# A change to a kernel

A Trainium2 kernel in Tile. Each change is traced through the code before it is run; then its result is given, and at the end why.

## The inputs

From the reference program:

~~~python
kernel_name = 'mk_adaln_d2_jaxref_r8_c41b63'
~~~

The reference program's inputs, by name, type and shape:

~~~text
L0_attn_x: float32 [8, 512, 128]
L0_attn_Wq: float32 [128, 128]
L0_attn_bq: float32 [128]
L0_attn_Aq: float32 [8, 128]
L0_attn_Bq: float32 [128, 8]
L0_attn_Wk: float32 [128, 128]
L0_attn_bk: float32 [128]
L0_attn_Ak: float32 [8, 128]
L0_attn_Bk: float32 [128, 8]
L0_attn_Wv: float32 [128, 128]
L0_attn_bv: float32 [128]
L0_attn_Av: float32 [8, 128]
L0_attn_Bv: float32 [128, 8]
L0_attn_Wo: float32 [128, 128]
L0_attn_bo: float32 [128]
L0_attn_Ao: float32 [8, 128]
L0_attn_Bo: float32 [128, 8]
L0_ffn_w_router: float32 [8, 128]
L0_ffn_W1: float32 [8, 512, 128]
L0_ffn_b1: float32 [8, 512]
L0_ffn_W2: float32 [8, 128, 512]
L0_ffn_b2: float32 [8, 128]
L0_ffn_Ws1: float32 [512, 128]
L0_ffn_bs1: float32 [512]
L0_ffn_Ws2: float32 [128, 512]
L0_ffn_bs2: float32 [128]
L0_c: float32 [8, 128]
L0_wmod: float32 [128, 768]
L1_attn_conv_w: float32 [128, 1, 4]
L1_attn_conv_b: float32 [128]
L1_attn_Win: float32 [128, 80]
L1_attn_b_in: float32 [80]
L1_attn_Wout: float32 [16, 128]
L1_attn_b_out: float32 [128]
L1_attn_A_log: float32 [16]
L1_ffn_dw_kernel: float32 [128, 1, 3]
L1_ffn_dw_bias: float32 [128]
L1_ffn_pw_w: float32 [128, 128]
L1_ffn_pw_b: float32 [128]
L1_ffn_router_w: float32 [8, 128]
L1_ffn_router_b: float32 [8]
L1_ffn_expert_w: float32 [8, 128, 128]
L1_ffn_expert_b: float32 [8, 128]
L1_ffn_out_w: float32 [128, 128]
L1_ffn_out_b: float32 [128]
L1_ffn_norm_w: float32 [128]
L1_ffn_ff_down_w: float32 [32, 128]
L1_ffn_ff_down_b: float32 [32]
L1_ffn_ff_up_w: float32 [128, 32]
L1_ffn_ff_up_b: float32 [128]
L1_c: float32 [8, 128]
L1_wmod: float32 [128, 768]
~~~

## The kernel

This version passes the check below. Parts that the changes do not touch are left out, as marked.

~~~python
import math
from contextlib import ExitStack
import concourse.bass as bass
import concourse.tile as tile
from concourse import mybir
from concourse.masks import make_identity
from concourse._compat import with_exitstack
from concourse.bass import IndirectOffsetOnAxis
FP = mybir.dt.float32
I32 = mybir.dt.int32
U32 = mybir.dt.uint32
AF = mybir.ActivationFunctionType
ALU = mybir.AluOpType
AX = mybir.AxisListType
PSUM = bass.MemoryType.PSUM
B, S, D = 8, 512, 128
P = 128
NC4 = S // P
NT = B * NC4
NE, NF = 8, 4
HD = 8
QSCALE = 1.0 / math.sqrt(HD)
LORA_SCALE = 2.0
MOE_SCALE = 1.0 / math.sqrt(1.0 + 2.0 / 8.0)
A_EPS = 1e-4
BLK = 256
PB = (6, 2)
PC = tuple(n * NC4 for n in PB)
CAP = tuple(n * S for n in PB)
NBLK = tuple(2 * n * S // BLK + NE - 1 for n in PB)
def home(b):
    return (0, b) if b < PB[0] else (1, b - PB[0])
COLS = {}
# ... lines 34 to 41 left out
NCOLS = _n
class InOrder:
    def __init__(self, engine, pin):
        self.engine, self.pin = engine, pin
    def __getattr__(self, name):
        call = getattr(self.engine, name)
        return lambda *args, **kwargs: self.pin(call(*args, **kwargs))
@with_exitstack
def tile_adaln_two_blocks(
# ... lines 51 to 65 left out
    fdt: bass.AP,
    fut: bass.AP,
    fdb: bass.AP,
    out: bass.AP,
):
    nc = tc.nc
    pin = tc.keep_in_program_order
    V, A, G, Q = (InOrder(e, pin) for e in (nc.vector, nc.scalar, nc.gpsimd, nc.sync))
    T = nc.tensor
    const = ctx.enter_context(tc.tile_pool(name="const", bufs=1))
    stat = ctx.enter_context(tc.tile_pool(name="stat", bufs=4))
    def ct(shape, name):
        return const.tile(shape, FP, tag=name, name=name)
    pc = ct([P, NCOLS], "pc")
    Q.dma_start(out=pc, in_=pcols)
    xs = [ct([P, NC4, D], f"x{b}") for b in range(B)]
    def load_x(b):
        Q.dma_start(out=xs[b], in_=x_in[b].rearrange("(c p) d -> p c d", p=P))
    load_x(0)
    ident = ct([P, P], "ident")
# ... lines 86 to 92 left out
    l1w_sb = ct([P, 10, D], "l1w_sb")
    rb_sb = ct([P, NE], "rb_sb")
    fdt_sb = ct([P, 32], "fdt_sb")
    fut_sb = ct([32, D], "fut_sb")
    fdb_sb = ct([32, 1], "fdb_sb")
    def load_later():
        Q.dma_start(out=wrout_sb, in_=wrout)
        Q.dma_start(out=b2_sb[0:NE, :], in_=b2)
        c_bs2 = COLS["bs2"][0]
        Q.dma_start(out=b2_sb[NE : NE + 1, :], in_=pcols[:, c_bs2 : c_bs2 + 1].rearrange("p o -> o p"))
        Q.dma_start(out=ws1, in_=w1t[:, NE, :])
        Q.dma_start(out=ws2, in_=w2t[:, NE, :, :])
        Q.dma_start(out=win_sb, in_=win)
        Q.dma_start(out=ssm_sb, in_=ssm)
        Q.dma_start(out=l1w_sb, in_=l1w)
        Q.dma_start(out=rb_sb, in_=rb.partition_broadcast(P))
        Q.dma_start(out=fdt_sb, in_=fdt)
        Q.dma_start(out=fut_sb, in_=fut)
        Q.dma_start(out=fdb_sb, in_=fdb)
    def col(name, i=0, n=1):
        a = COLS[name][0] + i
        return pc[:, a : a + n]
# ... lines 115 to 120 left out
    before = ct([P, P], "before")
# ... lines 122 to 132 left out
    V.tensor_reduce(spare, heads[:, :, :, 0], AX.X, ALU.add)
    zero = ct([P, 1], "zero")
    V.memset(zero, 0.0)
    zeros = ct([P, P], "zeros")
    V.memset(zeros, 0.0)
    mpads = []
    for m in range(4):
        mp = ct([P, NC4, P], f"mpad{m}")
        G.memset(mp, 0.0)
        mpads.append(mp)
    wqk = ct([P, 4, D], "wqk")
    bqs = ct([P, 1], "bqs")
# ... lines 145 to 150 left out
    sb_rows = ct([P, B, D], "sb_rows")
    cb_rows = ct([P, B, D], "cb_rows")
    def new_stats(name):
        return ct([P, NT, 2], f"mv_{name}"), ct([P, NT], f"rstd_{name}")
    def stats(xap, mv, b):
        for c in range(NC4):
            st = stat.tile([P, 6], FP, tag="bnst", name="bnst")
            V.bn_stats(st, xap[:, c, :])
            V.bn_aggr(mv[:, b * NC4 + c, :], st)
    def modulate(dst, pt, mod, ks, kc, b):
        A.activation(
            dst,
            pt.rearrange("p c t -> p (c t)"),
            AF.Identity,
            bias=mod[:, ks, b : b + 1],
            scale=mod[:, kc, b : b + 1],
        )
    def folded(out, src):
# ... lines 169 to 172 left out
        while n > 1:
            n //= 2
            if n > 1:
                dst = stat.tile([P, NC4 * NE * n], FP, tag=f"fold{n}", name=f"fold{n}", bufs=1)[:, 0 : flat_n * n]
# ... lines 177 to 182 left out
    def ranks(p, pool, on):
# ... lines 184 to 186 left out
        gt = pool.tile(shape, FP, tag="rk_gt", name="rk_gt", bufs=1)
        eq = pool.tile(shape, FP, tag="rk_eq", name="rk_eq", bufs=1)
# ... lines 189 to 192 left out
        rk = pool.tile([P, NC4, NE], FP, tag="rk", name="rk")
# ... lines 194 to 198 left out
    def bc8(t):
        return t.unsqueeze(2).to_broadcast([P, NC4, NE])
    def root_begin(r, var, eps, scale=None, on=None):
        on = on or V
        v = stat.tile([P, NC4], FP, tag="var4", name="var4", bufs=8)
        if scale is None:
            on.tensor_scalar(v, var, eps, None, ALU.add)
        else:
            on.tensor_scalar(v, var, scale, eps, ALU.mult, ALU.add)
        G.tensor_tensor(r, v, mhalf, ALU.pow)
        return v
    def root_end(r, v, on=None):
        on = on or V
        if on is V:
            q = stat.tile([P, NC4], FP, tag="var4", name="q4", bufs=8)
            V.tensor_tensor(q, r, r, ALU.mult)
            V.scalar_tensor_tensor(q, q, -0.5, v, ALU.mult, ALU.mult)
            V.scalar_tensor_tensor(r, q, 1.5, r, ALU.add, ALU.mult)
        else:
            on.tensor_tensor(v, v, r, ALU.mult)
            on.tensor_tensor(v, v, r, ALU.mult)
            on.tensor_scalar(v, v, -0.5, 1.5, ALU.mult, ALU.add)
            on.tensor_tensor(r, r, v, ALU.mult)
    dram = ctx.enter_context(tc.tile_pool(name="rows", bufs=1, space=bass.MemoryType.DRAM))
    x_rows = [dram.tile([NE * CAP[h], D], FP, tag=f"x_rows{h}", name=f"x_rows{h}") for h in range(2)]
    y_rows = [dram.tile([NBLK[h] * BLK, D], FP, tag=f"y_rows{h}", name=f"y_rows{h}") for h in range(2)]
    g_rows = [dram.tile([NE, S], FP, tag=f"g_rows{b}", name=f"g_rows{b}") for b in range(B)]
    m_rows = [dram.tile([B, D], FP, tag=f"m_rows{k}", name=f"m_rows{k}") for k in range(9)]
    h_chan = [dram.tile([P, S], FP, tag=f"h_chan{b}", name=f"h_chan{b}") for b in range(B)]
    mv1, rs1 = new_stats("l0a")
    mv2, rs2 = new_stats("l0f")
    LEAD = 6
    STEPS = 4 * 4 * B
    ES = 28
    kp = ctx.enter_context(tc.tile_pool(name="kp", bufs=1, side="right"))
    route_cm = tc.tile_pool(name="fr", bufs=2, side="right")
    fr = route_cm.__enter__()
    with tc.tile_pool(name="at", bufs=2) as at, tc.tile_pool(name="sc", bufs=4, space=PSUM) as psc, tc.tile_pool(
        name="mx", bufs=2, space=PSUM
    ) as pmx:
        ate_cm = tc.tile_pool(name="ate", bufs=1)
        ate = ate_cm.__enter__()
        vaugs = []
        for i in range(2):
            va = ate.tile([P, NC4, 16, 32], FP, tag=f"vaug{i}", name=f"vaug{i}")
# ... lines 244 to 246 left out
        def pair(name):
            return pmx.tile([P, 2, S], FP, tag="mx", name=name)
        def bank(name):
            return psc.tile([P, NC4, P], FP, tag="sc", name=name)
        def flat(ps):
            return ps.rearrange("p c t -> p (c t)")
        def early(shape, name):
            return ate.tile([shape[0], S], FP, tag="es", name=name, bufs=ES)[:, 0 : shape[1]]
        wq_sb = early([P, S], "wq_sb")
        A.dma_start(out=wq_sb, in_=wqkvo.rearrange("p n d -> p (n d)"))
# ... lines 257 to 272 left out
        def silu_c():
            A.activation(sc_t, col("c0", 0, 16), AF.Silu)
# ... lines 275 to 289 left out
        def clamp(mod, scale):
            for k in (2, 5):
                g = mod[:, k, :]
                mag = stat.tile([P, B], FP, tag="mag", name="mag")
                V.scalar_tensor_tensor(mag, g, -1.0, g, ALU.mult, ALU.max)
                V.tensor_scalar(mag, mag, 0.25, None, ALU.max)
                V.tensor_scalar(g, g, 0.0, 2.0, ALU.is_ge, ALU.mult)
                V.scalar_tensor_tensor(g, g, -1.0, mag, ALU.add, ALU.mult)
            if scale is not None:
                V.tensor_scalar(mod[:, 5, :], mod[:, 5, :], scale, None, ALU.mult)
        def low_rank():
            pl = bank("plr")
            for n in range(4):
                q = slice(n * D, (n + 1) * D)
                pin(T.matmul(pl[:, n, :], lhsT=lora_sb[0][:, q], rhs=lora_sb[1][:, q], start=True, stop=True))
            V.scalar_tensor_tensor(
                wqk.rearrange("p n d -> p (n d)"), flat(pl), LORA_SCALE, wq_sb, ALU.mult, ALU.add
            )
            V.tensor_scalar(bqs, col("bq"), QSCALE, None, ALU.mult)
        gab = ct([P, B], "gab")
        def out_bias():
            pe = bank("pe0")
            pin(T.matmul(pe[:, 0, 0:1], lhsT=wqk[:, 3, :], rhs=col("bv"), start=True, stop=True))
            V.tensor_add(boe, pe[:, 0, 0:1], col("bo"))
            V.tensor_scalar(gab, mod0[:, 2, :], boe, None, ALU.mult)
        def mod_rows(src, n):
            pg = bank("prow")
            pin(T.matmul(pg[0:B, 0, :], lhsT=src, rhs=ident, start=True, stop=True))
            row = early([B, D], "mrow")
            A.copy(row, pg[0:B, 0, :])
            Q.dma_start(out=m_rows[n], in_=row)
        def mod_rows_in(dst, n):
            Q.dma_start(out=dst, in_=m_rows[n].partition_broadcast(P))
        batch, group, es_of, part_of = {}, {}, {}, {}
        def load_stats(b, c):
            st = stat.tile([P, 6], FP, tag="bnst", name="bnst")
            V.bn_stats(st, xs[b][:, c, :])
            V.bn_aggr(mv1[:, b * NC4 + c, :], st)
        def load_root(b, step=None):
            r = rs1[:, b * NC4 : (b + 1) * NC4]
            if step != 1:
                batch["root"] = root_begin(r, mv1[:, b * NC4 : (b + 1) * NC4, 1], 1e-5, on=V if b == 0 else G)
            if step != 0:
                root_end(r, batch.pop("root"), on=V if b == 0 else G)
        def keep_busy(n):
            ps = bank("idle")
            for _ in range(n):
                pin(T.matmul(ps[:, 0, :], lhsT=ident, rhs=ident, start=True, stop=True))
        def load_batch(b, step):
            if step == 0:
                xh = ate.tile([P, NC4, D], FP, tag="xh", name="xh")
# ... lines 341 to 348 left out
            else:
# ... lines 350 to 353 left out
                ht = ate.tile([P, S], FP, tag="ht", name="ht")
                modulate(ht, pt, mod0, 0, 1, b)
                batch[b]["ht"] = ht
        def project_batch(b, step):
            d = batch[b]
            if step == 0:
                d["ps"] = ps = pair("pqk")
                for n in range(2):
                    pin(T.matmul(ps[:, n, :], lhsT=wqk[:, n, :], rhs=d["ht"], start=True, stop=True))
                d["q"] = ate.tile([P, S], FP, tag="qf", name="qf", bufs=2)
                A.activation(d["q"], ps[:, 0, :], AF.Identity, bias=bqs, scale=QSCALE)
            else:
                d["k"] = ate.tile([P, S], FP, tag="kf", name="kf", bufs=2)
                A.activation(d["k"], d.pop("ps")[:, 1, :], AF.Identity, bias=col("bk"))
# ... lines 368 to 380 left out
        def split(g):
            b, m = g // 4, g % 4
            sp = (m + 1) % 4
            qt = ate.tile([P, S], FP, tag="qt", name="qt", bufs=3)
            kt = ate.tile([P, S], FP, tag="kt", name="kt", bufs=3)
            (V if g == 0 else G).tensor_scalar(qt, batch[b]["q"], mask[:, m : m + 1], zero, ALU.mult, ALU.add)
            G.tensor_scalar(kt, batch[b]["k"], mask[:, m : m + 1], spare[:, sp : sp + 1], ALU.mult, ALU.add)
            group[g] = (qt, kt)
# ... lines 389 to 423 left out
        def max_done(g):
            qt, _ = group[g]
            pt = bank("pmt")
            for c in range(NC4):
                pin(T.transpose(pt[:, c, :], mpads[g % 4][:, c, :], ident))
            V.scalar_tensor_tensor(qt, flat(pt), -1.0, qt, ALU.mult, ALU.add)
# ... lines 430 to 444 left out
        def exps(t, found):
            for j, ps in found:
                es = ate.tile([P, S], FP, tag="es", name="es", bufs=ES)
                A.activation(es, ps, AF.Exp)
                es_of[t, j] = es
        def weigh(g, qc):
# ... lines 451 to 464 left out
            if qc == 0:
                part_of[g] = at.tile([P, NC4, P], FP, tag="part", name="part")
            A.copy(part_of[g][:, qc, :], ps[:, 0, :])
        def normalise(g):
# ... lines 469 to 473 left out
            if m == 0:
                batch[b]["o"] = at.tile([P, NC4, D], FP, tag="o", name="o", bufs=1)
            p4 = pt.rearrange("p c (j r) -> p c j r", r=32)
            rd = stat.tile([P, NC4, 4], FP, tag="rd", name="rd")
# ... lines 478 to 480 left out
        def channels_back(b):
            o = batch[b]["o"]
            pt = bank("pot")
            for c in range(NC4):
                pin(T.transpose(pt[:, c, :], o[:, c, :], ident))
            ot = at.tile([P, S], FP, tag="ot", name="ot", bufs=1)
            A.copy(ot, flat(pt))
            wo = at.tile([P, D], FP, tag="wo", name="wo")
            G.tensor_tensor(wo, wqk[:, 3, :], ga_rows[:, b, :], ALU.mult)
            batch[b]["ot"], batch[b]["wo"] = ot, wo
        def out_proj(b):
            d = batch.pop(b)
            py = bank("py")
            for c in range(NC4):
                pin(T.matmul(py[:, c, :], lhsT=d["ot"][:, c * P : (c + 1) * P], rhs=d["wo"], start=True, stop=True))
            V.tensor_add(xs[b], xs[b], py)
        def out_stats(b, c):
            st = stat.tile([P, 6], FP, tag="bnst", name="bnst")
            V.bn_stats(st, xs[b][:, c, :])
            V.bn_aggr(mv2[:, b * NC4 + c, :], st)
        after = {}
        def at_slot(s, do):
            after.setdefault(s, []).append(do)
# ... lines 504 to 540 left out
        for h in range(2):
            def kept(shape, name, kind=FP):
                return kp.tile(shape, kind, tag=f"{name}{h}", name=f"{name}{h}")
# ... lines 544 to 560 left out
        def tokens(b, step):
            toks = half[home(b)[0]]["tok"]
            if step == 0:
                r4, m4 = rs2[:, b * NC4 : (b + 1) * NC4], mv2[:, b * NC4 : (b + 1) * NC4, :]
                root_end(r4, root_begin(r4, m4[:, :, 1], 1e-5, on=G), on=G)
                nm = chosen["nm"] = stat.tile([P, NC4], FP, tag="nm", name="nm")
                G.tensor_tensor(nm, m4[:, :, 0], r4, ALU.mult)
                G.tensor_scalar(nm, nm, -1.0, None, ALU.mult)
            elif step <= NC4:
                if step == 1:
                    toks[b] = fr.tile([P, NC4, D], FP, tag="tok", name="tok", bufs=3)
# ... lines 572 to 583 left out
        def turn(b):
            tok = half[home(b)[0]]["tok"][b]
            pt = bank("ptf")
            for c in range(NC4):
                pin(T.transpose(pt[:, c, :], tok[:, c, :], ident))
            hf = fr.tile([P, S], FP, tag="hf", name="hf", bufs=1)
            A.copy(hf, flat(pt))
            Q.dma_start(out=h_chan[b], in_=hf)
            half[home(b)[0]]["hf"] = hf
        def route(b):
            h, j = home(b)
            hh, i4 = half[h], slice(NC4 * j, NC4 * j + NC4)
            pl = bank("pl")
            for c in range(NC4):
                pin(
                    T.matmul(
                        pl[:, c, 0:NE], lhsT=hh["hf"][:, c * P : (c + 1) * P], rhs=wrout_sb[:, 0, :], start=True, stop=True
                    )
                )
            A.copy(hh["probs"][:, i4, :], pl[:, :, 0:NE])
        def choose(b, step):
# ... lines 605 to 607 left out
            if step == 0:
                mx = stat.tile([P, NC4], FP, tag="mx4", name="mx4")
# ... lines 610 to 613 left out
            elif step == 2:
                sm = stat.tile([P, NC4], FP, tag="sm4", name="sm4")
# ... lines 616 to 620 left out
            else:
                rk = chosen.pop("rk")
                sel = chosen[b] = fr.tile([P, NC4, NE], FP, tag="sel", name="sel")
# ... lines 624 to 628 left out
                tmp = fr.tile([P, 2, NC4, NE], FP, tag="tmp", name="tmp")
                G.tensor_tensor(tmp, which, pr.unsqueeze(1).to_broadcast([P, 2, NC4, NE]), ALU.mult)
                folded(hh["gates"][:, :, i4], tmp)
        def place(b, step):
            h, j = home(b)
            hh, i4 = half[h], slice(NC4 * j, NC4 * j + NC4)
            if step == 0:
# ... lines 636 to 640 left out
                cnt = fr.tile([P, 2, NC4 * NE], FP, tag="cnt", name="cnt")
                A.copy(cnt, ps[:, 0:2, 0 : NC4 * NE])
                chosen["cnt"] = cnt
            elif step == 1:
# ... lines 645 to 647 left out
                inc = chosen["inc"] = fr.tile([P, NE, NC4], FP, tag="inc", name="inc")
# ... lines 649 to 651 left out
            else:
                inc = chosen.pop("inc")
                tmp = fr.tile([P, 2, NC4, NE], FP, tag="tmp", name="tmp")
# ... lines 655 to 657 left out
                ux = chosen["ux", b] = fr.tile([P, 2, NC4], U32, tag="ux", name="ux")
                G.tensor_copy(ux, hh["xrows"][:, :, i4])
        def scatter(b, n):
            h, _ = home(b)
            c, k = n // 2, n % 2
            pin(
                nc.gpsimd.indirect_dma_start(
                    out=x_rows[h],
                    out_offset=IndirectOffsetOnAxis(ap=chosen["ux", b][:, k, c : c + 1], axis=0),
                    in_=half[h]["tok"][b][:, c, :],
                    in_offset=None,
                )
            )
        TABLE = 3 + NF
        blocks = {}
        def table(h, step):
            hh, n, j = half[h], NBLK[h], CAP[h] // BLK
            shape = [P, n, NE]
            def tt(m, name):
                return fr.tile([P, NBLK[0] * NE], FP, tag=name, name=name, bufs=1)[:, 0:m]
            if step == 0:
                own = stat.tile([P, NE], FP, tag="own", name="own")
                V.scalar_tensor_tensor(own, count[:, 0:NE], -float(CAP[h]), hh["next"], ALU.mult, ALU.add)
                cmp = tt(NE * j, "cmp").rearrange("p (e j) -> p e j", j=j)
                steps = stat.tile([P, CAP[0] // BLK], FP, tag="steps", name="steps")[:, 0:j]
# ... lines 683 to 689 left out
                ends = stat.tile([P, NE], FP, tag="ends", name="ends")
# ... lines 691 to 693 left out
                ahead = stat.tile([P, NE], FP, tag="ahead", name="ahead")
# ... lines 695 to 710 left out
                V.tensor_copy(hh["of"], of)
# ... lines 712 to 728 left out
        def rows_back(h):
            hh = half[h]
            shape = [P, 2, PC[h], NE]
            tmp = fr.tile([P, 2 * PC[0] * NE], FP, tag="tmph", name="tmph", bufs=1)[:, 0 : 2 * PC[h] * NE]
            tmp = tmp.rearrange("p (k c e) -> p k c e", k=2, e=NE)
            V.tensor_tensor(
                tmp, hh["which"], hh["shift"].unsqueeze(1).unsqueeze(1).to_broadcast(shape), ALU.mult
            )
            yr = stat.tile([P, 2, PC[0]], FP, tag="yr", name="yr", bufs=1)[:, :, 0 : PC[h]]
            V.tensor_reduce(yr, tmp, AX.X, ALU.add)
            V.tensor_tensor(hh["yrows"], yr, hh["xrows"], ALU.add)
        def fill(h, i, n):
            wide = x_rows[h].rearrange("(p r) d -> p (r d)", p=P).rearrange("p (k s) -> p k s", s=P)
            Q.dma_start(out=wide[:, i : i + n, :], in_=zeros.unsqueeze(1).to_broadcast([P, n, P]))
# ... lines 743 to 755 left out
        def slot(s):
            t, half_ = s // 2, s % 2
            u = t + LEAD
            if t < 0 <= u and half_ == 0:
                maxima_first(u)
            found = scores(t, half_) if 0 <= t < STEPS else []
            reduce = maxima(u, 1 - half_) if 0 <= t and u < STEPS else None
            exps(t, found)
            if reduce is not None:
                reduce()
            for do in after.get(s, []):
                do()
# ... lines 768 to 770 left out
        def when(t, do, *args):
            events.setdefault(t, []).append(lambda: do(*args))
        def lt(shape, name, tag=None, bufs=1):
            return lw.tile(shape, FP, tag=tag or name, name=name, bufs=bufs)
        def b4(b):
            return slice(NC4 * b, NC4 * b + NC4)
        shared, turned = {}, {}
        def routed(h, i):
            def locate(it):
                it["e"], it["r"] = (
                    nc.values_load(
                        half[h][name][0:1, i : i + 1],
                        engines=[mybir.EngineType.SP],
                        min_val=0,
                        max_val=most,
                        skip_runtime_bounds_check_because="held to the last one by a minimum",
                    )
                    for name, most in (("of", NE - 1), ("row0", NE * CAP[h] - BLK))
                )
            def fetch(it):
                if "r" not in it:
                    locate(it)
                it["xg"] = fr.tile([P, 2, D], FP, tag="xg", name="xg", bufs=4)
                Q.dma_start(out=it["xg"], in_=x_rows[h][bass.ds(it["r"], BLK), :].rearrange("(c p) d -> p c d", p=P))
            def fetch_1(it):
                it["w1"] = fr.tile([P, NF * P], FP, tag="w1b", name="w1b", bufs=3)
                Q.dma_start(out=it["w1"], in_=w1t[:, bass.ds(it["e"], 1), :].rearrange("p o f -> p (o f)"))
            def fetch_2(it):
                it["w2"] = fr.tile([P, NF, D], FP, tag="w2b", name="w2b", bufs=3)
                Q.dma_start(
                    out=it["w2"].rearrange("p f d -> p (f d)"),
                    in_=w2t[:, bass.ds(it["e"], 1), :, :].rearrange("p o f d -> p (o f d)"),
                )
            def turn_in(it):
                ps = bank("pxt")
                for c in range(2):
                    pin(T.transpose(ps[:, c, :], it["xg"][:, c, :], ident))
                it["x"] = fw.tile([P, BLK], FP, tag="xt", name="xt", bufs=3)
                V.tensor_copy(it["x"], flat(ps)[:, 0:BLK])
            def leave(it, py):
                yb = fw.tile([P, 2, D], FP, tag="yb", name="yb", bufs=3)
                A.copy(yb, py[:, 0:2, :])
                Q.dma_start(
                    out=y_rows[h][BLK * i : BLK * (i + 1), :].rearrange("(c p) d -> p c d", p=P), in_=yb
                )
            return {
                "locate": locate,
                "fetch": fetch,
                "fetch_1": fetch_1,
                "fetch_2": fetch_2,
                "turn_in": turn_in,
                "first": lambda py: None,
                "leave": leave,
                "bias": lambda f: half[h]["bias"][:, i, f : f + 1],
            }
        def everyone(b, i):
            h, j = home(b)
            hh = half[h]
            def fetch(it):
                if i == 0:
                    turned[b] = fw.tile([P, S], FP, tag="hl", name="hl", bufs=3)
                    Q.dma_start(out=turned[b], in_=h_chan[b])
                it["w1"], it["w2"] = ws1, ws2
                it["x"] = turned[b][:, BLK * i : BLK * (i + 1)]
            def turn_in(it):
                pg = bank("pgt")
                c0 = NC4 * j + 2 * i
                for c in range(2):
                    pin(T.transpose(pg[0 : NE + 1, c, :], hh["gate"][:, c0 + c, :], ident))
                it["gt"] = fw.tile([NE + 1, BLK], FP, tag="gt", name="gt", bufs=4)
                V.tensor_copy(it["gt"], flat(pg)[0 : NE + 1, 0:BLK])
            def first(it, py):
                for c in range(2):
                    pin(
                        T.matmul(
                            py[:, c, :],
                            lhsT=it["gt"][:, c * P : (c + 1) * P],
                            rhs=b2_sb,
                            start=(c == 0),
                            stop=False,
                            skip_group_check=True,
                        )
                    )
            def leave(it, py):
                if i == 0:
                    shared[b] = lt([P, NC4, D], "sh", bufs=B)
                A.copy(shared[b][:, 2 * i : 2 * i + 2, :], py[:, 0:2, :])
            it = {
                "fetch": fetch,
                "fetch_1": lambda it: None,
                "fetch_2": lambda it: None,
                "turn_in": turn_in,
                "leave": leave,
                "bias": lambda f: col("bs1", f),
                "shared": True,
            }
            it["first"] = lambda py: first(it, py)
            return it
        def up(it):
            ph = pair("ph").rearrange("p a (b t) -> p (a b) t", t=BLK)
            for f in range(NF):
                pin(T.matmul(ph[:, f, :], lhsT=it["w1"][:, f * P : (f + 1) * P], rhs=it["x"], start=True, stop=True))
            it["hid"] = fw.tile([P, NF, BLK], FP, tag="hid", name="hid")
            for f in range(NF):
                A.activation(it["hid"][:, f, :], ph[:, f, :], AF.Gelu_apprx_tanh, bias=it["bias"](f))
# ... lines 876 to 923 left out
        def two_stats(b, mv, i):
            for c in (2 * i, 2 * i + 1):
                st = stat.tile([P, 6], FP, tag="bnst", name="bnst")
                V.bn_stats(st, xs[b][:, c, :])
                V.bn_aggr(mv[:, b * NC4 + c, :], st)
        k1 = {}
        def rows_out(src, n):
            pg = bank("prow")
            pin(T.matmul(pg[0:B, 0, :], lhsT=src, rhs=ident, start=True, stop=True))
            row = lt([P, S], "mrow", tag="gt1", bufs=2)[0:B, 0:D]
            A.copy(row, pg[0:B, 0, :])
            Q.dma_start(out=m_rows[n], in_=row)
        def rows_in(dst, n):
            for k, d in enumerate(dst):
                w = B // len(dst)
                Q.dma_start(out=d, in_=m_rows[n][w * k : w * k + w, :].partition_broadcast(P))
        def scaled_rows(k, c, n):
            g = stat.tile([P, B], FP, tag="mag", name="gcol")
            V.tensor_scalar(g, mod1[:, k, :], col(c), None, ALU.mult)
            rows_out(g, n)
        def states_1():
            rep = lt([16, 8, 16], "rep")
            V.tensor_copy(rep, ident[0:16, 0:16].unsqueeze(1).to_broadcast([16, 8, 16]))
            pr = flat(bank("prep"))
            pin(
                T.matmul(
                    pr[:, 0 : 6 + D], lhsT=rep.rearrange("n b m -> n (b m)"), rhs=ssm_sb, start=True, stop=True
                )
            )
# ... lines 953 to 957 left out
            for h in range(2):
                V.tensor_scalar(wop[:, h, :], sr[:, 6:], hm[:, h : h + 1], None, ALU.mult)
            bias = k1["bias"] = lt([P, 3], "sbias")
            V.tensor_copy(bias[:, 0:1], sr[:, 1:2])
            V.tensor_add(bias[:, 1:3], sr[:, 2:5:2], sr[:, 3:6:2])
            V.tensor_scalar(bias[:, 1:3], bias[:, 1:3], 0.5, None, ALU.mult)
            wip = k1["wip"] = lt([P, 3, 2, 32], "wip")
            V.memset(wip, 0.0)
            for h in range(2):
                c = slice(16 * h, 16 * h + 16)
                V.tensor_copy(wip[:, 0, h, c], win_sb[:, 0:16])
                for k in (1, 2):
# ... lines 970 to 987 left out
        def pointwise():
            pwk = k1["pwk"] = lt([P, 3, D], "pwk")
            for t in range(3):
                V.tensor_scalar(pwk[:, t, :], l1w_sb[:, 0, :], col("dw_k", t), None, ALU.mult)
            pp = flat(bank("ppb"))
            pin(T.matmul(pp[:, 0:1], lhsT=l1w_sb[:, 0, :], rhs=col("dw_bias"), start=True, stop=True))
            pwb = k1["pwb"] = lt([P, 1], "pwb")
            V.tensor_add(pwb, pp[:, 0:1], col("pw_b"))
            pwb2 = k1["pwb2"] = lt([P, 1], "pwb2")
            V.tensor_scalar(pwb2, pwb, 0.5, None, ALU.mult)
        held = {}
        def centre(b, mv, rs, v):
            r = rs[:, b4(b)]
            root_end(r, v)
            nm = stat.tile([P, NC4], FP, tag="nm", name="nm")
            V.scalar_tensor_tensor(nm, mv[:, b4(b), 0], -1.0, r, ALU.mult, ALU.mult)
            xh = lt([P, NC4, D], "xh", bufs=2)
            for c in range(NC4):
                A.activation(
                    xh[:, c, :], xs[b][:, c, :], AF.Identity, bias=nm[:, c : c + 1], scale=r[:, c : c + 1]
                )
            return xh
        def channels(b, xh, ks, kc, lead, tail):
            hq = lt([P, S + 2], "hq", bufs=3)
            if lead:
                G.memset(hq[:, 0:lead], 0.0)
            if tail:
                G.memset(hq[:, lead + S : lead + S + tail], 0.0)
            pt = bank("ptn")
            for c in range(NC4):
                pin(T.transpose(pt[:, c, :], xh[:, c, :], ident))
            modulate(hq[:, lead : lead + S], pt, mod1, ks, kc, b)
            return hq
        GROUPS = ((0, 1, 2, 3), (4, 5), (6, 7))
        def place_in_group(b):
            h = next(h for h, g in enumerate(GROUPS) if b in g)
            j = GROUPS[h].index(b)
            return h, slice(32 * (j // 2), 32 * (j // 2) + 32), j % 2
        def ssm_root(b):
            held["v3", b] = root_begin(rs3[:, b4(b)], mv3[:, b4(b), 1], 1e-5)
        def ssm_centre(b):
            held["xh", b] = centre(b, mv3, rs3, held.pop(("v3", b)))
        def ssm_bias(b):
            G.tensor_tensor(xs[b], xs[b], gab_rows[:, b : b + 1, :].to_broadcast([P, NC4, D]), ALU.add)
        def ssm_channels(b):
            held["hp", b] = channels(b, held.pop(("xh", b)), 0, 1, 1, 1)
        def ssm_conv(b, step):
            hp, n = held["hp", b], S - 1
            if step == 0:
                xc = held["xc", b] = lt([P, S], "xc", bufs=2)
                G.memset(xc[:, n:S], 0.0)
                V.tensor_scalar(xc[:, 0:n], hp[:, 0:n], col("conv_w", 0), col("conv_b"), ALU.mult, ALU.add)
            xc = held["xc", b]
            for k in (2 * step, 2 * step + 1):
                if k > 0:
                    V.scalar_tensor_tensor(
                        xc[:, 0:n], hp[:, k : k + n], col("conv_w", k), xc[:, 0:n], ALU.mult, ALU.add
                    )
            if step == 1:
# ... lines 1047 to 1069 left out
        def chained(h, name, tag=None):
            held[name] = lt([P, S], name, tag=tag)[0 : 16 * len(GROUPS[h]), :]
            return held[name]
        def of_states(h, name, i=0):
            return k1[name][0 : 16 * len(GROUPS[h]), i : i + 1]
        def chain_1(h, step):
            if step == 0:
                A.activation(chained(h, "u"), held["dl"], AF.Abs)
            else:
                u = held["u"]
                A.activation(u, u, AF.Exp, scale=-1.0)
                A.activation(u, u, AF.Ln, bias=ones[0 : 16 * len(GROUPS[h]), 0:1])
        def chain_2(h, step):
            dl, u = held["dl"], held["u"]
            if step == 0:
                V.scalar_tensor_tensor(dl, dl, 0.0, u, ALU.max, ALU.add)
                da = chained(h, "da")
                G.tensor_scalar(da, dl, of_states(h, "asm"), None, ALU.mult)
                ts = chained(h, "ts")
                G.tensor_scalar(ts, da, 1.0 / 6.0, 0.5, ALU.mult, ALU.add)
                G.tensor_tensor(ts, ts, da, ALU.mult)
                G.tensor_scalar(ts, ts, 1.0, of_states(h, "small"), ALU.add, ALU.mult)
            else:
                A.activation(chained(h, "ab"), dl, AF.Exp, scale=of_states(h, "an"))
        def chain_3(h, step):
            if step == 0:
                bs = chained(h, "bs", "da")
                V.tensor_scalar(bs, held["ab"], -1.0, of_states(h, "inva"), ALU.add, ALU.mult)
            else:
                bs = held["bs"]
                V.tensor_add(bs, bs, held["ts"])
                V.scalar_tensor_tensor(bs, held["bi"], of_states(h, "bias", 1), bs, ALU.add, ALU.mult)
        def chain_4(h):
            hh, ci = held["u"], held["ci"]
            V.tensor_tensor_scan(hh, held["ab"], held["bs"], 0.0, ALU.mult, ALU.add)
            V.scalar_tensor_tensor(ci, ci, of_states(h, "bias", 2), hh, ALU.add, ALU.mult)
        def out_weights(h):
            for b in GROUPS[h]:
                _, r, i = place_in_group(b)
                wo = held["wo", b] = lt([P, D], "wo1", bufs=4)
                G.tensor_tensor(wo[r, :], k1["wop"][r, i, :], ga_rows[r, b, :], ALU.mult)
        def ssm_out(b):
            _, r, _ = place_in_group(b)
            wo = held.pop(("wo", b))
            py = bank("py1")
            for c in range(NC4):
                pin(
                    T.matmul(
                        py[:, c, :], lhsT=held["ci"][r, c * P : (c + 1) * P], rhs=wo[r, :], start=True, stop=True
                    )
                )
            V.tensor_add(xs[b], xs[b], py)
        x1s, ffn = {}, {}
        def ffn_root(b):
            held["v4", b] = root_begin(rs4[:, b4(b)], mv4[:, b4(b), 1], 1e-5)
        def ffn_centre(b):
            held["xh", b] = centre(b, mv4, rs4, held.pop(("v4", b)))
        def ffn_bias(b):
            G.tensor_tensor(xs[b], xs[b], cb_rows[:, b : b + 1, :].to_broadcast([P, NC4, D]), ALU.add)
        def ffn_channels(b):
            held["hq", b] = channels(b, held.pop(("xh", b)), 3, 4, 2, 0)
        def ffn_pointwise(b):
            hq = held.pop(("hq", b))
            pw = flat(bank("pw"))
            for t in range(3):
                pin(T.matmul(pw, lhsT=k1["pwk"][:, t, :], rhs=hq[:, t : t + S], start=(t == 0), stop=(t == 2)))
            x1 = flat(lt([P, NC4, D], "x1", tag="sh", bufs=B))
            if b in GROUPS[0]:
                th = lt([P, S], "th", tag="gt1", bufs=2)
                A.activation(th, pw, AF.Tanh, bias=k1["pwb2"], scale=0.5)
                V.tensor_scalar(x1, pw, k1["pwb"], 0.5, ALU.add, ALU.mult)
                V.scalar_tensor_tensor(x1, th, 1.0, x1, ALU.add, ALU.mult)
            else:
                A.activation(x1, pw, AF.Silu, bias=k1["pwb"])
            G.tensor_tensor(x1, hq[:, 2 : S + 2], x1, ALU.add)
            x1s[b] = x1
        def ffn_logits(b):
            x1 = x1s[b]
            pl = bank("pl1")
            for c in range(NC4):
                pin(
                    T.matmul(
                        pl[:, c, 0:NE], lhsT=x1[:, c * P : (c + 1) * P], rhs=wrout_sb[:, 1, :], start=True, stop=True
                    )
                )
            lg = stat.tile([P, NC4, NE], FP, tag="prob", name="lg")
            V.tensor_tensor(lg, pl[:, :, 0:NE], rb_sb.unsqueeze(1).to_broadcast([P, NC4, NE]), ALU.add)
            ffn[b] = {"lg": lg}
        def ffn_ranks(b):
            lg = ffn[b]["lg"]
            shape = [P, NC4, NE, NE]
            pj, pe = lg.unsqueeze(2).to_broadcast(shape), lg.unsqueeze(3).to_broadcast(shape)
            gt = ffn[b]["gt"] = lw.tile(shape, FP, tag="rk_gt", name="rk_gt", bufs=2)
            eq = ffn[b]["eq"] = lw.tile(shape, FP, tag="rk_eq", name="rk_eq", bufs=2)
            V.tensor_tensor(eq, pj, pe, ALU.is_equal)
            G.tensor_tensor(eq, eq, tri.unsqueeze(1).to_broadcast(shape), ALU.mult)
            V.tensor_tensor(gt, pj, pe, ALU.is_gt)
        def ffn_chosen(b):
            f = ffn[b]
            lg, gt = f["lg"], f.pop("gt")
            V.tensor_tensor(gt, gt, f.pop("eq"), ALU.add)
            rk = f["rk"] = lt([P, NC4, NE], "rk", bufs=4)
            V.tensor_reduce(rk, gt, AX.X, ALU.add)
            z = f["z"] = lt([P, NC4, NE], "z", bufs=4)
            V.scalar_tensor_tensor(z, rk, 2.0, lg, ALU.is_lt, ALU.mult)
            sm = stat.tile([P, NC4], FP, tag="sm4", name="sm4")
            V.tensor_reduce(sm, z, AX.X, ALU.add)
            V.scalar_tensor_tensor(z, lg, 2.0, bc8(sm), ALU.mult, ALU.subtract)
        def ffn_tanh(b):
            A.activation(ffn[b]["z"], ffn[b]["z"], AF.Tanh, scale=0.5)
        def ffn_gates(b):
            f = ffn[b]
            z, rk = f.pop("z"), f.pop("rk")
            V.tensor_scalar(z, z, 1.0, 0.5, ALU.add, ALU.mult)
            gate = f["gate"] = stat.tile([P, NC4, NE], FP, tag="gate1", name="gate1")
            V.scalar_tensor_tensor(gate, rk, 2.0, z, ALU.is_lt, ALU.mult)
        def ffn_gates_out(b):
            pg = flat(bank("pgt1"))
            for c in range(NC4):
                pin(T.transpose(pg[0:NE, c * P : (c + 1) * P], ffn[b]["gate"][:, c, :], ident))
            gt = lt([NE, S], "gt1", bufs=2)
            A.copy(gt, pg[0:NE, :])
            Q.dma_start(out=g_rows[b], in_=gt)
        def ffn_spread(b, i):
            g = ffn[b].setdefault("g", [])
            gb = er.tile([P, 2, S], FP, tag="gb", name="gb", bufs=5)
            Q.dma_start(out=gb, in_=g_rows[b][2 * i : 2 * i + 2, :].partition_broadcast(P))
            g.append(gb)
        def sums_of(b):
            return 4 if 4 <= b < B - 1 else 1
        def ffn_residual(b):
            f = ffn[b]
            xb = ek.tile([P, S], FP, tag="x1b", name="x1b", bufs=2)
            A.activation(xb, x1s[b], AF.Identity, bias=col("out_b"))
            f["xb"] = xb
        def add_up(b, x, w, start, stop):
            for c in range(NC4):
                pin(
                    T.matmul(
                        ffn[b]["r"][:, c, :],
                        lhsT=x[:, c * P : (c + 1) * P],
                        rhs=w,
                        start=(start and c == 0),
                        stop=stop,
                        skip_group_check=True,
                    )
                )
        def expert_in(b, e):
            pe = flat(bank("pe"))
            pin(T.matmul(pe, lhsT=l1w_sb[:, 2 + e, :], rhs=x1s[b], start=True, stop=True))
            ye = ek.tile([P, S], FP, tag="ye", name="ye", bufs=5)
            A.activation(ye, pe, AF.Silu, bias=col("eb", e))
            ffn[b]["ye", e] = ye
        def expert_gate(b, e):
            f = ffn[b]
            t = f["t", e] = er.tile([P, S], FP, tag="t", name="t", bufs=5)
            on = G if b < 4 and e % 2 else V
            on.tensor_tensor(t, f.pop(("ye", e)), f["g"][e // 2][:, e % 2, :], ALU.mult)
            n = 1
            while 2 * n <= sums_of(b) and (e + 1) % (2 * n) == 0:
                G.tensor_tensor(t, f.pop(("t", e - n)), t, ALU.add)
                n *= 2
        def sum_begin(b):
            f = ffn[b]
            f["r"] = pair("r").rearrange("p a (c d) -> p (a c) d", d=D)[:, 0:NC4, :]
            add_up(b, f.pop("xb"), ident, True, False)
        def expert_sum(b, e):
            f = ffn[b]
            if ("t", e) in f:
                add_up(b, f.pop(("t", e)), l1w_sb[:, 1, :], False, e == NE - 1)
        def rms_squares(b):
            f = ffn[b]
            f["ss"] = stat.tile([P, NC4], FP, tag="ss4", name="ss4")
            sq = ek.tile([P, D], FP, tag="sq", name="sq", bufs=1)
            for c in range(NC4):
                A.activation(sq, f["r"][:, c, :], AF.Square, accum_out=f["ss"][:, c : c + 1])
        def rms_root(b):
            f = ffn[b]
            f["rr"] = stat.tile([P, NC4], FP, tag="rr4", name="rr4")
            f["v"] = root_begin(f["rr"], f["ss"], 1e-6, 1.0 / D)
        def rms_scale(b):
            f = ffn[b]
            root_end(f["rr"], f["v"])
            h2 = f["h2"] = ek.tile([P, NC4, D], FP, tag="h2", name="h2", bufs=1)
            for c in range(NC4):
                A.activation(h2[:, c, :], f["r"][:, c, :], AF.Copy, scale=f["rr"][:, c : c + 1])
            f["diag"] = ek.tile([P, D], FP, tag="diag", name="diag", bufs=4)
            G.tensor_scalar(f["diag"], ident, mod1[:, 5, b : b + 1], None, ALU.mult)
            f["up"] = ek.tile([32, D], FP, tag="futg", name="futg", bufs=4)
            G.tensor_tensor(f["up"], fut_sb, mpads[b // 4][0:32, b % 4, :], ALU.mult)
        def rms_turn(b):
            f = ffn[b]
            pt = bank("ph2")
            for c in range(NC4):
                pin(T.transpose(pt[:, c, :], f["h2"][:, c, :], ident))
            f["h2t"] = flat(lt([P, NC4, D], "h2t", tag="sh", bufs=B))
            A.activation(f["h2t"], flat(pt), AF.Copy, scale=col("norm_w"))
        def ff_down(b):
            f = ffn[b]
            pf = flat(bank("pf"))
            pin(T.matmul(pf[0:32, :], lhsT=fdt_sb, rhs=f["h2t"], start=True, stop=True))
            f["ff"] = ek.tile([32, S], FP, tag="ff", name="ff", bufs=4)
            A.activation(f["ff"], pf[0:32, :], AF.Gelu, bias=fdb_sb)
        def ff_up(b):
            f = ffn[b]
            pu = bank("pu")
            for c in range(NC4):
                q = slice(c * P, (c + 1) * P)
                pin(
                    T.matmul(
                        pu[:, c, :], lhsT=f["h2t"][:, q], rhs=f["diag"], start=(c == 0), stop=False, skip_group_check=True
                    )
                )
            for c in range(NC4):
                q = slice(c * P, (c + 1) * P)
                pin(
                    T.matmul(
                        pu[:, c, :], lhsT=f["ff"][:, q], rhs=f["up"], start=False, stop=True, skip_group_check=True
                    )
                )
            V.tensor_add(xs[b], xs[b], pu)
            Q.dma_start(out=out[b].rearrange("(c p) d -> p c d", p=P), in_=xs[b])
        work = [routed(0, i) for i in range(NBLK[0])]
        work += [everyone(b, i) for b in range(PB[0]) for i in range(BLK // P)]
        work += [routed(1, i) for i in range(NBLK[1])]
        work += [everyone(b, i) for b in range(PB[0], B) for i in range(BLK // P)]
        n = len(work)
        last = B - 1
        for (do, *args), t in zip(steps, (7, 9, 9, 10, 10, 11, 12, *range(13, 30))):
            when(t, do, last, *args)
        for i in range(TABLE):
            when(22 + i, table, 1, i)
        when(21, rows_back, 0)
        when(29, rows_back, 1)
        when(6, rows_out, mod1[:, 2, :], 4)
        when(7, scaled_rows, 2, "b_out", 5)
        when(9, rows_in, [ga_rows], 4)
        when(11, rows_in, [gab_rows], 5)
        when(12, rows_out, mod1[:, 5, :], 6)
        when(13, rows_out, mod0[:, 5, :], 7)
        when(14, scaled_rows, 5, "ff_up_b", 8)
        when(15, rows_in, mpads[0:2], 6)
        when(17, rows_in, [sb_rows], 7)
        when(19, rows_in, [cb_rows], 8)
        when(23, states_1)
        when(26, states_2)
        when(28, pointwise)
        def later(t, us):
            while us > 0:
                us -= 4.0 if t < n else 2.2
                t += 1
            return t
        def chain(h, t, lags):
            steps = ((chain_1, 0), (chain_1, 1), (chain_2, 0), (chain_2, 1), (chain_3, 0), (chain_3, 1), (chain_4,))
            for (do, *args), i in zip(steps, lags):
                when(t + i, do, h, *args)
# ... lines 1326 to 1345 left out
        for b in range(B):
            t = base[b]
            for e in range(NE):
                when(t + e + 3, expert_gate, b, e)
            when(max(t - 1, n), ffn_residual, b)
            when(t + 5, ffn_bias, b)
            every = sums_of(b)
            lag = 4 if b == last else 5 if every == 1 else 6
            when(t + every - 1 + lag, sum_begin, b)
            for e in range(every - 1, NE, every):
# ... lines 1356 to 1358 left out
            when(late + 2, rms_root, b)
            when(late + (4 if b < last else 3), rms_scale, b)
            when(late + (6 if b < last else 4), rms_turn, b)
        for bs, t in ((range(4), base[5] + NE), (range(4, 7), base[6] + 20), ((7,), base[7] + 16)):
            for b in bs:
# ... lines 1364 to 1421 left out
        LAST = 2 * STEPS + 8
# ... lines 1423 to 1431 left out
        lw_cm = tc.tile_pool(name="lw", bufs=1, reuse_waits="tile")
        lw = lw_cm.__enter__()
        fw_cm = tc.tile_pool(name="fw", bufs=2, reuse_waits="tile")
# ... lines 1435 to 1459 left out
        ek_cm = tc.tile_pool(name="ek", bufs=1, reuse_waits="tile")
        ek = ek_cm.__enter__()
        er_cm = tc.tile_pool(name="er", bufs=1, side="right", reuse_waits="tile")
# ... lines 1463 to 1469 left out
def kernel(**inputs):
# ... lines 1471 to 1474 left out
    def f(n):
        return a["L0_ffn_" + n]
    def q(n):
        return a["L0_attn_" + n]
    def s(n):
        return a["L1_attn_" + n]
    def g(n):
        return a["L1_ffn_" + n]
    columns = {
        "bq": q("bq"), "bk": q("bk"), "bv": q("bv"), "bo": q("bo"), "bs2": f("bs2"), "conv_b": s("conv_b"),
        "b_out": s("b_out"), "dw_bias": g("dw_bias"), "pw_b": g("pw_b"), "out_b": g("out_b"),
        "norm_w": g("norm_w"), "ff_up_b": g("ff_up_b"), "b1": f("b1").reshape(NE * NF, P).T,
        "bs1": f("bs1").reshape(NF, P).T, "eb": g("expert_b").T, "c0": a["L0_c"].T, "c1": a["L1_c"].T,
        "conv_w": s("conv_w").reshape(D, 4), "dw_k": g("dw_kernel").reshape(D, 3),
# ... lines 1489 to 1513 left out
    for name, v in arrays.items():
        v = np.ascontiguousarray(v)
        feeds[f"in_{name}"] = v
        args.append(nc.dram_tensor(f"in_{name}", v.shape, mybir.dt.from_np(v.dtype), kind="ExternalInput").ap())
    args.append(nc.dram_tensor("out_0", (B, S, D), FP, kind="ExternalOutput").ap())
# ... lines 1519 to 1523 left out
~~~

## The check

Each version is built for the chip and then run in the instruction-level simulator with its race detector on. The run must end, and the outputs must be finite and agree with the reference within bounds. A version can fail by a data race, a semaphore race, a deadlock, NaN or inf, wrong values, a read of memory that it has not written, or a refusal by the build. The simulator fills memory that was never written with NaN and refuses most reads of bytes that still belong to an earlier tile. Tile gives a tile its slot at its first write; tiles of one tag take their slots in the order in which the code first writes them, while other ready work may be reordered; a deadlock over slots is found when the kernel is built.

## Change 1, to the kernel above

~~~diff
--- before.py
+++ after.py
@@ -93,8 +93,8 @@
     l1w_sb = ct([P, 10, D], "l1w_sb")
     rb_sb = ct([P, NE], "rb_sb")
     fdt_sb = ct([P, 32], "fdt_sb")
-    fut_sb = ct([32, D], "fut_sb")
-    fdb_sb = ct([32, 1], "fdb_sb")
+    fut_sb = ct([P, D], "fut_sb")
+    fdb_sb = ct([P, 1], "fdb_sb")
     def load_later():
         Q.dma_start(out=wrout_sb, in_=wrout)
         Q.dma_start(out=b2_sb[0:NE, :], in_=b2)
@@ -107,8 +107,9 @@
         Q.dma_start(out=l1w_sb, in_=l1w)
         Q.dma_start(out=rb_sb, in_=rb.partition_broadcast(P))
         Q.dma_start(out=fdt_sb, in_=fdt)
-        Q.dma_start(out=fut_sb, in_=fut)
-        Q.dma_start(out=fdb_sb, in_=fdb)
+        for j in range(4):
+            Q.dma_start(out=fut_sb[32 * j : 32 * j + 32, :], in_=fut)
+            Q.dma_start(out=fdb_sb[32 * j : 32 * j + 32, :], in_=fdb)
     def col(name, i=0, n=1):
         a = COLS[name][0] + i
         return pc[:, a : a + n]
@@ -993,6 +994,10 @@
             pin(T.matmul(pp[:, 0:1], lhsT=l1w_sb[:, 0, :], rhs=col("dw_bias"), start=True, stop=True))
             pwb = k1["pwb"] = lt([P, 1], "pwb")
             V.tensor_add(pwb, pp[:, 0:1], col("pw_b"))
+            pd = bank("pdb")
+            for j in range(4):
+                pin(T.matmul(pd[32 * j : 32 * j + 32, 0, 0:1], lhsT=fdt_sb, rhs=col("ff_up_b"), start=True, stop=True))
+            V.tensor_tensor(fdb_sb, fdb_sb, pd[:, 0, 0:1], ALU.subtract)
             pwb2 = k1["pwb2"] = lt([P, 1], "pwb2")
             V.tensor_scalar(pwb2, pwb, 0.5, None, ALU.mult)
         held = {}
@@ -1119,13 +1124,11 @@
                     )
                 )
             V.tensor_add(xs[b], xs[b], py)
-        x1s, ffn = {}, {}
+        x1s, ffn, last = {}, {}, B - 1
         def ffn_root(b):
             held["v4", b] = root_begin(rs4[:, b4(b)], mv4[:, b4(b), 1], 1e-5)
         def ffn_centre(b):
             held["xh", b] = centre(b, mv4, rs4, held.pop(("v4", b)))
-        def ffn_bias(b):
-            G.tensor_tensor(xs[b], xs[b], cb_rows[:, b : b + 1, :].to_broadcast([P, NC4, D]), ALU.add)
         def ffn_channels(b):
             held["hq", b] = channels(b, held.pop(("xh", b)), 3, 4, 2, 0)
         def ffn_pointwise(b):
@@ -1241,6 +1244,8 @@
             f = ffn[b]
             f["ss"] = stat.tile([P, NC4], FP, tag="ss4", name="ss4")
             sq = ek.tile([P, D], FP, tag="sq", name="sq", bufs=1)
+            if b == last:
+                A.activation(sq[:, 0:1], zero, AF.Gelu)
             for c in range(NC4):
                 A.activation(sq, f["r"][:, c, :], AF.Square, accum_out=f["ss"][:, c : c + 1])
         def rms_root(b):
@@ -1252,24 +1257,29 @@
             root_end(f["rr"], f["v"])
             h2 = f["h2"] = ek.tile([P, NC4, D], FP, tag="h2", name="h2", bufs=1)
             for c in range(NC4):
-                A.activation(h2[:, c, :], f["r"][:, c, :], AF.Copy, scale=f["rr"][:, c : c + 1])
+                if b == last and c % 2:
+                    V.tensor_scalar(h2[:, c, :], f["r"][:, c, :], f["rr"][:, c : c + 1], None, ALU.mult)
+                else:
+                    A.activation(h2[:, c, :], f["r"][:, c, :], AF.Copy, scale=f["rr"][:, c : c + 1])
             f["diag"] = ek.tile([P, D], FP, tag="diag", name="diag", bufs=4)
             G.tensor_scalar(f["diag"], ident, mod1[:, 5, b : b + 1], None, ALU.mult)
-            f["up"] = ek.tile([32, D], FP, tag="futg", name="futg", bufs=4)
-            G.tensor_tensor(f["up"], fut_sb, mpads[b // 4][0:32, b % 4, :], ALU.mult)
+            f["up"] = ek.tile([P, D], FP, tag="futg", name="futg", bufs=4)
+            G.tensor_tensor(f["up"], fut_sb, mpads[b // 4][:, b % 4, :], ALU.mult)
         def rms_turn(b):
             f = ffn[b]
             pt = bank("ph2")
             for c in range(NC4):
                 pin(T.transpose(pt[:, c, :], f["h2"][:, c, :], ident))
             f["h2t"] = flat(lt([P, NC4, D], "h2t", tag="sh", bufs=B))
-            A.activation(f["h2t"], flat(pt), AF.Copy, scale=col("norm_w"))
+            A.activation(f["h2t"], flat(pt), AF.Identity, scale=col("norm_w"), bias=col("ff_up_b"))
         def ff_down(b):
             f = ffn[b]
-            pf = flat(bank("pf"))
-            pin(T.matmul(pf[0:32, :], lhsT=fdt_sb, rhs=f["h2t"], start=True, stop=True))
-            f["ff"] = ek.tile([32, S], FP, tag="ff", name="ff", bufs=4)
-            A.activation(f["ff"], pf[0:32, :], AF.Gelu, bias=fdb_sb)
+            pf = bank("pf")[:, 0, :]
+            for j in range(NC4):
+                q = slice(j * P, (j + 1) * P)
+                pin(T.matmul(pf[32 * j : 32 * j + 32, :], lhsT=fdt_sb, rhs=f["h2t"][:, q], start=True, stop=True))
+            f["ff"] = ek.tile([P, P], FP, tag="ff", name="ff", bufs=4)
+            A.activation(f["ff"], pf, AF.Gelu, bias=fdb_sb)
         def ff_up(b):
             f = ffn[b]
             pu = bank("pu")
@@ -1281,20 +1291,21 @@
                     )
                 )
             for c in range(NC4):
-                q = slice(c * P, (c + 1) * P)
+                g = slice(32 * c, 32 * c + 32)
                 pin(
                     T.matmul(
-                        pu[:, c, :], lhsT=f["ff"][:, q], rhs=f["up"], start=False, stop=True, skip_group_check=True
-                    )
-                )
-            V.tensor_add(xs[b], xs[b], pu)
-            Q.dma_start(out=out[b].rearrange("(c p) d -> p c d", p=P), in_=xs[b])
+                        pu[:, c, :], lhsT=f["ff"][g, :], rhs=f["up"][g, :], start=False, stop=True, skip_group_check=True
+                    )
+                )
+            to = out[b].rearrange("(c p) d -> p c d", p=P)
+            for cs in (slice(0, 2), slice(2, 4)) if b == last else (slice(0, 4),):
+                V.tensor_add(xs[b][:, cs, :], xs[b][:, cs, :], pu[:, cs, :])
+                Q.dma_start(out=to[:, cs, :], in_=xs[b][:, cs, :])
         work = [routed(0, i) for i in range(NBLK[0])]
         work += [everyone(b, i) for b in range(PB[0]) for i in range(BLK // P)]
         work += [routed(1, i) for i in range(NBLK[1])]
         work += [everyone(b, i) for b in range(PB[0], B) for i in range(BLK // P)]
         n = len(work)
-        last = B - 1
         for (do, *args), t in zip(steps, (7, 9, 9, 10, 10, 11, 12, *range(13, 30))):
             when(t, do, last, *args)
         for i in range(TABLE):
@@ -1307,10 +1318,8 @@
         when(11, rows_in, [gab_rows], 5)
         when(12, rows_out, mod1[:, 5, :], 6)
         when(13, rows_out, mod0[:, 5, :], 7)
-        when(14, scaled_rows, 5, "ff_up_b", 8)
         when(15, rows_in, mpads[0:2], 6)
         when(17, rows_in, [sb_rows], 7)
-        when(19, rows_in, [cb_rows], 8)
         when(23, states_1)
         when(26, states_2)
         when(28, pointwise)
@@ -1348,7 +1357,6 @@
             for e in range(NE):
                 when(t + e + 3, expert_gate, b, e)
             when(max(t - 1, n), ffn_residual, b)
-            when(t + 5, ffn_bias, b)
             every = sums_of(b)
             lag = 4 if b == last else 5 if every == 1 else 6
             when(t + every - 1 + lag, sum_begin, b)
~~~

### Trace

1. Hunks in order.
- `fut_sb` and `fdb_sb` grow from 32 to 128 partitions, still tiles of `const`.
- `load_later` fills them with four DMAs each, at partitions 0, 32, 64, 96.
- `pointwise` gains `pd = bank("pdb")` (tag `sc`), four matmuls, and an in-place subtract on `fdb_sb`.
- `last` moves up; `ffn_bias` goes.
- `rms_squares` gains a one-column Gelu for b = 7.
- `rms_scale` uses VectorE on chunks 1 and 3 for b = 7; `futg` becomes [128,128].
- `rms_turn` adds `ff_up_b` as a bias.
- `ff_down` writes four 32-partition column tiles of one bank; `ff` becomes [128,128].
- `ff_up` takes `lhsT=f["ff"][g, :]` and `rhs=f["up"][g, :]` with g = 32c:32c+32; the add and output DMA are split in two for b = 7.
- The events for row 8 (`scaled_rows`, `rows_in [cb_rows]`) and `ffn_bias` go.

2. Loads. For j = 0..3, `fut_sb[32 * j : 32 * j + 32, :]` receives the 32 rows of `fut`, ending at partition 127; `fdb_sb` likewise. Is any partition unwritten? 4·32 = 128, so none. A [32,128] FP tile already reserved 512 B on every partition, so `fut_sb`, `fdb_sb` and `futg` do not grow. `ff` falls from 2048 to 512 B per slot. Space cannot be the failure.

3. Arithmetic of the folded bias. Formerly `scaled_rows(5, "ff_up_b", 8)` produced rows ff_up_b · mod1[5], and `ffn_bias` added them to `xs[b]`. Now `h2t` holds norm_w·h2 + ff_up_b, and the product with `f["diag"]` = ident · mod1[5] contributes ff_up_b · mod1[5] in `pu`. Does `ff_down` see a shifted input? Its product gains fdt.T @ ff_up_b, and `V.tensor_tensor(fdb_sb, fdb_sb, pd[:, 0, 0:1], ALU.subtract)` removes exactly that. The values agree apart from rounding.

4. The `pd` matmuls. `lhsT=fdt_sb` is [128,32] and `rhs=col("ff_up_b")` is [128,1]; the output is [32,1] at partitions 32j. Each has `start=True`. Does j = 1 erase j = 0? The Trainium skill's PSUM page says such a start clears written bits over the bank times only the quadrants written, and clears no data. All four quadrants therefore retain their values. Column tiles may access the same bank together on disjoint partitions. The subtract reads 128 written partitions with one PSUM operand, which VectorE may do. `pointwise` is at t = 28; `fdb_sb` and `fdt_sb` are written by `load_later`, whose call is not printed, but Tile tracks read after write. `pd` is one more `sc` tile among four slots, with its reader in the same function: no slot cycle arises.

5. `last`. It is bound in `x1s, ffn, last = {}, {}, B - 1`, before every printed closure that uses it is called. The later `for ... when(t, do, last, *args)` finds 7 as before.

6. `rms_squares`, b = 7: `A.activation(sq[:, 0:1], zero, AF.Gelu)` writes the first column of `sq`; `zero` was memset by `V.memset(zero, 0.0)`. The next ScalarE instruction overwrites `sq`, a tracked write after write. No NaN enters: gelu of 0 is finite and is never consumed.

7. `rms_scale`, b = 7: c = 0 and 2 on ScalarE, c = 1 and 3 on VectorE, all reading `f["r"]`, four 128-column chunks in one bank. Could two engines collide there? Tile orders any same-bank pair from different engines within a tensor, so the reads serialise. The scalar `f["rr"][:, c : c + 1]` is [128,1] in SBUF. All four chunks of `h2` are written before `rms_turn` transposes them.

8. `f["up"]`: `mpads[b // 4][:, b % 4, :]` is now read on 128 partitions. `rows_in(mpads[0:2], 6)` at t = 15 uses `partition_broadcast(P)` for rows 0..3 and 4..7, so b = 0, 4, 7 find (0,0), (1,0), (1,3), filled on every partition.

9. `ff_down`: output chunk j sits on partitions 32j, columns 0..127; each is a complete group with K = 128. `bank("pf")[:, 0, :]` is then read on 128 partitions with a 128-partition bias. Shapes match, and partition 32j + r holds hidden unit r of token chunk j. These are column tiles of one bank, which closes as in step 4.

10. `ff_up`, the second loop. `pu = bank("pu")` is [128, 4, 128] FP: 4·128·4 = 2048 B, exactly one bank. The first loop uses K = 128: c = 0 has `start=True`, clearing the bank's bits on all quadrants; c = 1..3 overwrite where clear. Then:
- c = 0: operands on partitions 0..31, output columns 0..127;
- c = 1: operands on 32..63, columns 128..255;
- c = 2: operands on 64..95, columns 256..383;
- c = 3: operands on 96..127, columns 384..511.
The sums are right: chunk c's hidden units meet the replica of `up` at the same partitions.

11. Which array tiles run these? The row position comes from the start partition of `lhsT` and `rhs`, so c = 0..3 are four different row tiles, K = 32, M = 128. The outputs cover all four quadrants of the same bank. Is anything holding c = 1 until c = 0 has written? Only `pin`, which preserves queue order on TensorE, with no semaphore between. The skill's TensorE page describes matmuls in distinct row groups as running concurrently, starting about 4 ns apart, while each streams 128 columns. The PSUM page states that different row tiles may not access one bank at the same time and that software must keep them apart; disjoint columns do not help, and 4 or more fp32 columns raise the collision error. Tile's bank tracking leaves two TensorE writes in queue order only, which is insufficient across row tiles.

12. Did the old form share this? There every `f["ff"][:, q]` and `f["up"]` began at partition 0, a single row tile. `ssm_out` uses one slice `r` for all four chunks of a bank, also one row tile per bank. So the change introduces the mix, for every b from the first call of `ff_up`. The four instructions are adjacent in one loop, with no other engine's result required between c = 0 and c = 3.

13. Output. For b = 7 the slices 0:2 and 2:4 cover the four chunks; each DMA reads what the preceding add wrote. Removing the `cb_rows` load leaves no printed reader after `ffn_bias` goes; unprinted lines are not judged.

14. Weighing. The bias folding, replicated loads, column tiles and mixed-engine scaling close. The remaining fault is `ff_up`: four row tiles write a single bank with nothing ordering them. It recurs for every batch. The forecast is a PSUM bank conflict between TensorE writes; the residual doubt is whether the detector counts two writes from one engine's queue.

Verdict before the run: it fails with a data race (chance of passing: 27 in 100).

### Result

The version failed with a data race.

~~~text
PsumBankConflict: PSUM bank conflict (core 0): PE WRITE(pu_12391) and the earlier PE WRITE(pu_12391) both use PSUM bank 2, partitions 0-31, and nothing orders them: the earlier instruction is PE instruction #4983 and engine PE is only synchronized with PE instructions through #4959. PSUM collision: two Tensor Engine matmuls from different row tiles (stationary operands at SBUF partitions 0 and 32, tiling mode 32x128) write the same PSUM bank quadrant (partitions 0-127 and 0-127) without ordering. The PE array runs different row tiles of one tiling mode concurrently; on trn2 this is NRT error 1004 (PSUM_COLLISION) at 4 or more fp32 columns per matmul and silently wrong sums at 1-2 columns.
Prior Instruction I-12396 :  PE Matmult out=[dt.float32@pu_12391_set:[[512, 128], [1, 128]]] in=[dt.float32@futg_11586_set:[[128, 32], [1, 128]], dt.float32@ff_12334_set:[[128, 32], [1, 128]]] start_tensor_calc=False stop_tensor_calc=True tile_size=(32, 128) tile_position=(0, 0) 
Current Instruction I-12397 :  PE Matmult out=[dt.float32@pu_12391_set+128:[[512, 128], [1, 128]]] in=[dt.float32@futg_11586_set+4096:[[128, 32], [1, 128]], dt.float32@ff_12334_set+4096:[[128, 32], [1, 128]]] start_tensor_calc=False stop_tensor_calc=True tile_size=(32, 128) tile_position=(32, 0) 
~~~

## Trying a fix

Step 11 found it: I-12396 and I-12397 are c = 0 and c = 1 of the second `ff_up` loop, at tile positions (0, 0) and (32, 0), both writing `pu` in bank 2. One full-height product against a block-diagonal `up` removes the row tiles.

~~~diff
--- before.py
+++ after.py
@@ -999,4 +999,6 @@
                 pin(T.matmul(pd[32 * j : 32 * j + 32, 0, 0:1], lhsT=fdt_sb, rhs=col("ff_up_b"), start=True, stop=True))
             V.tensor_tensor(fdb_sb, fdb_sb, pd[:, 0, 0:1], ALU.subtract)
+            quad = k1["quad"] = lt([P, NC4], "quad")
+            V.tensor_reduce(quad, ident.rearrange("p (j r) -> p j r", r=32), AX.X, ALU.add)
             pwb2 = k1["pwb2"] = lt([P, 1], "pwb2")
             V.tensor_scalar(pwb2, pwb, 0.5, None, ALU.mult)
@@ -1264,6 +1266,10 @@
             f["diag"] = ek.tile([P, D], FP, tag="diag", name="diag", bufs=4)
             G.tensor_scalar(f["diag"], ident, mod1[:, 5, b : b + 1], None, ALU.mult)
-            f["up"] = ek.tile([P, D], FP, tag="futg", name="futg", bufs=4)
-            G.tensor_tensor(f["up"], fut_sb, mpads[b // 4][:, b % 4, :], ALU.mult)
+            shape = [P, NC4, D]
+            up_w = f["up"] = ek.tile(shape, FP, tag="futg", name="futg", bufs=4)
+            G.tensor_tensor(
+                up_w, fut_sb.unsqueeze(1).to_broadcast(shape), k1["quad"].unsqueeze(2).to_broadcast(shape), ALU.mult
+            )
+            G.tensor_tensor(up_w, up_w, mpads[b // 4][:, b % 4 : b % 4 + 1, :].to_broadcast(shape), ALU.mult)
         def rms_turn(b):
             f = ffn[b]
@@ -1291,11 +1297,5 @@
                     )
                 )
-            for c in range(NC4):
-                g = slice(32 * c, 32 * c + 32)
-                pin(
-                    T.matmul(
-                        pu[:, c, :], lhsT=f["ff"][g, :], rhs=f["up"][g, :], start=False, stop=True, skip_group_check=True
-                    )
-                )
+            pin(T.matmul(flat(pu), lhsT=f["ff"], rhs=flat(f["up"]), start=False, stop=True, skip_group_check=True))
             to = out[b].rearrange("(c p) d -> p c d", p=P)
             for cs in (slice(0, 2), slice(2, 4)) if b == last else (slice(0, 4),):
~~~

All writes to `pu` now have K = 128, so no row tiles mix. `quad` is 1 only where partition p lies in block j, so chunk j sums only its own hidden units. The four `futg` slots grow by 6144 B per partition, exactly what the four `ff` slots gave up; `quad` adds a few bytes. The products stay on GpSimd at partition 0. Doubt remains over space in the unprinted pools and over a later fault at b = 7. Chance of passing: 85 in 100.

The patched version passed the check.

The run confirms that a single full-height product into `pu` clears the conflict and that the outputs agree; the patched version was not run on a chip. It cures the fault and adds no ordering. Given up are the four K = 32 products and the small `up`: GpSimd now makes two passes over 512 columns where one of 128 stood. The packed `ff` stays. `ssm_out` needs no mending.

## Why change 1 failed

The rule is in the Trainium skill's PSUM page: different row tiles may not write one bank quadrant at the same time, and software must order them. `pin` gives queue order on TensorE, which is no such ordering, and disjoint columns do not help.

The earlier `ff_up` was protected because its `ff` and `up` operands all began at partition 0, one row tile. A chip would be harmed: the page gives error 1004 at 4 or more columns, and these matmuls have 128.

The trace in hindsight. Step 11 decided it, and steps 10 and 12 hold: the operand table and the single bank recount correctly, and the old form had one row tile per bank.

Step 14's doubt, whether two writes from one engine's queue count, is settled: they do when they come from different row tiles of one tiling mode and write the same PSUM bank quadrant without ordering. The patched version keeps the folded bias, the four column tiles in `pd` and `pf`, the added Gelu, the two-engine scaling and the split output, and it passed, so the values they give, apart from that of the Gelu, which nothing reads, were compared together, though none was tested alone. Step 4's "Tile tracks read after write" was applied to a `load_later` call that is left out.

To carry over. When matmuls with K below 128 take operands at different start partitions, check that no two row tiles of one tiling mode write one PSUM bank quadrant with nothing but queue order between them. Giving each row tile its own bank is the simple way, and one full-height product, as here, is another; disjoint columns do not separate them.
